# Expert-tile streaming in the MoE phase: operand loads divided between the sync and scalar queues

A Trainium2 kernel in raw Bass, reviewed for correctness before it was run.

## The reference

~~~python
import numpy as np
import jax
import jax.numpy as jnp
def _softmax(x, axis=-1):
    return jax.nn.softmax(x, axis=axis)
def _gelu(x):
    return jax.nn.gelu(x, approximate=True)
def _silu(x):
    return jax.nn.silu(x)
def _sigmoid(x):
    return jax.nn.sigmoid(x)
def _layernorm(x, axis=-1, eps=1e-05):
    m = jnp.mean(x, axis=axis, keepdims=True)
    v = jnp.var(x, axis=axis, keepdims=True)
    return (x - m) / jnp.sqrt(v + eps)
def _scatter_add(tgt, idx, src, axis=0):
    return tgt.at[idx].add(src)
def _segment_sum(src, seg, n):
    return jax.ops.segment_sum(src, seg, n)
kernel_name = 'mk_gps_d1_gnn_r8_3ffd64'
def setup_inputs(seed: int=0):
    np.random.seed(seed)
    _w = jnp.asarray
    def _rec_inputs():
        import jax
        import jax.numpy as jnp
        _gk = jax.random.key(seed)
        x = -0.0002117 + 1 * jax.random.normal(jax.random.fold_in(_gk, 1), (6250, 256), jnp.float32)
        _s = jax.random.randint(jax.random.fold_in(_gk, 2), (50000,), 0, 6250, jnp.int32)
        _d = jax.random.randint(jax.random.fold_in(_gk, 3), (50000,), 0, 6250, jnp.int32)
        _loop = jnp.arange(6250, dtype=jnp.int32)
        src = jnp.concatenate([_s, _d, _loop])
        dst = jnp.concatenate([_d, _s, _loop])
        _o = jnp.argsort(dst, stable=True)
        src = src[_o]
        dst = dst[_o]
        edge_weight = jax.random.uniform(jax.random.fold_in(_gk, 12), (106250,), jnp.float32, 0.0, 1)
        return (x, src, dst, edge_weight)
    x, src, dst, edge_weight = _rec_inputs()
    def _L0_gnn_setup():
        import jax, jax.numpy as jnp
        import numpy as np
        N_NODES = 12500
        N_EDGES = 200000
        D_IN = 256
        D_OUT = 256
        key = jax.random.key(seed)
        k1, k2, k3, k4, k5 = jax.random.split(key, 5)
        x = jax.random.normal(k1, (N_NODES, D_IN), dtype=jnp.float32)
        edge_src = jax.random.randint(k2, (N_EDGES,), 0, N_NODES, dtype=jnp.int32)
        edge_dst = jax.random.randint(k3, (N_EDGES,), 0, N_NODES, dtype=jnp.int32)
        edge_val = jax.random.uniform(k4, (N_EDGES,), dtype=jnp.float32)
        stdv = 1.0 / np.sqrt(D_OUT)
        weight = jax.random.uniform(k5, (D_IN, D_OUT), dtype=jnp.float32, minval=-stdv, maxval=stdv)
        return {'x': x, 'edge_src': edge_src, 'edge_dst': edge_dst, 'edge_val': edge_val, 'weight': weight}
    _L0_gnn_all = _L0_gnn_setup()
    _L0_gnn_in = {k: v for k, v in _L0_gnn_all.items() if k in ('weight',)}
    del _L0_gnn_all
    def _L0_mix_setup():
        import jax, jax.numpy as jnp
        import numpy as np
        HEADS = 8
        DIM_HEAD = 64
        EPS = 1e-05
        def _inst_norm_lastdim(t):
            mu = jnp.mean(t, axis=-1, keepdims=True)
            var = jnp.mean(jnp.square(t - mu), axis=-1, keepdims=True)
            return (t - mu) * jax.lax.rsqrt(var + EPS)
        key = jax.random.key(seed)
        k1, k2, k3, k4 = jax.random.split(key, 4)
        b, n, dim = (4, 1024, 256)
        inner = HEADS * DIM_HEAD
        x = jax.random.normal(k1, (b, n, dim), dtype=jnp.float32)
        Wqkv = jax.random.normal(k2, (3 * inner, dim), dtype=jnp.float32) * (1.0 / np.sqrt(dim))
        Wout = jax.random.normal(k3, (dim, inner), dtype=jnp.float32) * (1.0 / np.sqrt(inner))
        bout = jax.random.normal(k4, (dim,), dtype=jnp.float32) * 0.01
        return {'x': x, 'Wqkv': Wqkv, 'Wout': Wout, 'bout': bout}
    _L0_mix_all = _L0_mix_setup()
    _L0_mix_in = {k: v for k, v in _L0_mix_all.items() if k in ('Wqkv', 'Wout', 'bout')}
    del _L0_mix_all
    def _L0_ffn_setup():
        import jax, jax.numpy as jnp
        import numpy as np
        B, S, H, F, E, K = (8, 512, 256, 512, 16, 2)
        EPS = 1e-05
        key = jax.random.key(seed)
        ks = jax.random.split(key, 9)
        sc = 0.02
        return {'x': jax.random.normal(ks[0], (B, S, H), dtype=jnp.float32), 'gate_w': jax.random.normal(ks[1], (H, E), dtype=jnp.float32) * sc, 'gate_b': jnp.zeros((E,), dtype=jnp.float32), 'w1': jax.random.normal(ks[2], (E, H, F), dtype=jnp.float32) * sc, 'b1': jnp.zeros((E, F), dtype=jnp.float32), 'w2': jax.random.normal(ks[3], (E, F, H), dtype=jnp.float32) * sc, 'b2': jnp.zeros((E, H), dtype=jnp.float32), 'gamma': jnp.ones((H,), dtype=jnp.float32), 'beta': jnp.zeros((H,), dtype=jnp.float32)}
    _L0_ffn_all = _L0_ffn_setup()
    _L0_ffn_in = {k: v for k, v in _L0_ffn_all.items() if k in ('gate_w', 'gate_b', 'w1', 'b1', 'w2', 'b2', 'gamma', 'beta')}
    del _L0_ffn_all
    return {'x': x, 'src': src, 'dst': dst, 'edge_weight': edge_weight, 'L0_gnn_weight': _L0_gnn_in['weight'], 'L0_mix_Wqkv': _L0_mix_in['Wqkv'], 'L0_mix_Wout': _L0_mix_in['Wout'], 'L0_mix_bout': _L0_mix_in['bout'], 'L0_ffn_gate_w': _L0_ffn_in['gate_w'], 'L0_ffn_gate_b': _L0_ffn_in['gate_b'], 'L0_ffn_w1': _L0_ffn_in['w1'], 'L0_ffn_b1': _L0_ffn_in['b1'], 'L0_ffn_w2': _L0_ffn_in['w2'], 'L0_ffn_b2': _L0_ffn_in['b2'], 'L0_ffn_gamma': _L0_ffn_in['gamma'], 'L0_ffn_beta': _L0_ffn_in['beta']}
def reference(x, src, dst, edge_weight, L0_gnn_weight, L0_mix_Wqkv, L0_mix_Wout, L0_mix_bout, L0_ffn_gate_w, L0_ffn_gate_b, L0_ffn_w1, L0_ffn_b1, L0_ffn_w2, L0_ffn_b2, L0_ffn_gamma, L0_ffn_beta):
    import jax
    import jax.numpy as jnp
    def _L0_gnn_ref(x, edge_src, edge_dst, edge_val, weight):
        import jax, jax.numpy as jnp
        import numpy as np
        N_NODES = 12500
        N_EDGES = 200000
        D_IN = 256
        D_OUT = 256
        msgs = x[edge_src] * edge_val[:, None]
        agg = jax.ops.segment_sum(msgs, edge_dst, num_segments=x.shape[0])
        return agg @ weight
    def _L0_mix_ref(x, Wqkv, Wout, bout):
        import jax, jax.numpy as jnp
        import numpy as np
        HEADS = 8
        DIM_HEAD = 64
        EPS = 1e-05
        def _inst_norm_lastdim(t):
            mu = jnp.mean(t, axis=-1, keepdims=True)
            var = jnp.mean(jnp.square(t - mu), axis=-1, keepdims=True)
            return (t - mu) * jax.lax.rsqrt(var + EPS)
        b, n, dim = x.shape
        qkv = jnp.einsum('bnc,fc->bnf', x, Wqkv)
        q, k, v = jnp.split(qkv, 3, axis=-1)
        def to_heads(t):
            return t.reshape(b, n, HEADS, DIM_HEAD).transpose(0, 2, 1, 3)
        q, k, v = (to_heads(q), to_heads(k), to_heads(v))
        k = _inst_norm_lastdim(k)
        v = _inst_norm_lastdim(v)
        dots = jnp.einsum('bhnd,bhne->bhde', k, v)
        out = jnp.einsum('bhnd,bhde->bhne', q, dots) / n
        out = out.transpose(0, 2, 1, 3).reshape(b, n, HEADS * DIM_HEAD)
        return jnp.einsum('bnf,cf->bnc', out, Wout) + bout
    def _L0_ffn_ref(x, gate_w, gate_b, w1, b1, w2, b2, gamma, beta):
        import jax, jax.numpy as jnp
        import numpy as np
        B, S, H, F, E, K = (8, 512, 256, 512, 16, 2)
        EPS = 1e-05
        gate_logits = x @ gate_w + gate_b
        topk_vals, topk_idx = jax.lax.top_k(gate_logits, K)
        topk_w = jax.nn.softmax(topk_vals, axis=-1)
        h = jax.nn.relu(jnp.einsum('bsh,ehf->bsef', x, w1) + b1)
        expert_out = jnp.einsum('bsef,efh->bseh', h, w2) + b2
        sel = jnp.take_along_axis(expert_out, topk_idx[:, :, :, None], axis=2)
        moe = jnp.sum(topk_w[..., None] * sel, axis=2)
        y = x + moe
        mu = jnp.mean(y, axis=-1, keepdims=True)
        var = jnp.var(y, axis=-1, keepdims=True)
        return (y - mu) / jnp.sqrt(var + EPS) * gamma + beta
    xn = _layernorm(x, axis=-1)
    x = x + _L0_gnn_ref(xn, src, dst, edge_weight, L0_gnn_weight) + _L0_mix_ref(xn[None], L0_mix_Wqkv, L0_mix_Wout, L0_mix_bout)[0]
    x = x + _L0_ffn_ref(_layernorm(x, axis=-1)[None], L0_ffn_gate_w, L0_ffn_gate_b, L0_ffn_w1, L0_ffn_b1, L0_ffn_w2, L0_ffn_b2, L0_ffn_gamma, L0_ffn_beta)[0]
    return x
_drawn_inputs = setup_inputs
def setup_inputs(seed=0):
    import zlib
    import numpy as np
    out = dict(_drawn_inputs(seed))
    spreads = {'L0_ffn_gate_b': (0.0, 0.317),
     'L0_ffn_b1': (0.0, 0.8),
     'L0_ffn_b2': (0.0, 0.302),
     'L0_ffn_gamma': (1.0, 0.2),
     'L0_ffn_beta': (0.0, 0.1)}
    factors = {'L0_mix_bout': 8.0}
    for name, (base, spread) in spreads.items():
        noise = np.random.default_rng([zlib.crc32(name.encode()), seed]).standard_normal(out[name].shape)
        drawn = base * np.exp(spread * noise) if base else spread * noise
        out[name] = jnp.asarray(drawn.astype(out[name].dtype))
    for name, factor in factors.items():
        out[name] = (out[name] * factor).astype(out[name].dtype)
    return out
~~~

## The kernel before

This version passed the check below.

Parts that the change does not touch are left out, as marked.

~~~python
from contextlib import ExitStack
import concourse.bass as bass
from concourse import mybir
F32 = mybir.dt.float32
I32 = mybir.dt.int32
U32 = mybir.dt.uint32
ALU = mybir.AluOpType
ACT = mybir.ActivationFunctionType
AX = mybir.AxisListType
P = 128
N = 6250
D = 256
KD = D // P
CH = 7
NC = 7
NT = NC * CH
NP = NT * P
PADDED = NP - N
HEADS, DH = 8, 64
INNER = HEADS * DH
NJ = INNER // P
EPS = 1e-5
EDGES = 106250
GT = 4
BG = 2 * CH
BT = BG * GT
NB = -(-EDGES // (BT * P))
NG = NB * BG
ET = NB * BT
RING = 14
SEL = 8
W = 128
GW = 448
NW = NP // GW
E, F = 16, 512
FC = F // P
TS = 256
NS = (2 * N + E * (TS - 1)) // TS
NS += NS % 2
SLOTS = NS * TS
ZR = -(-(SLOTS + TS) // (NC * P))
XROWS = NC * ZR * P
assert NB == 2 * NC + 1 and BT % RING == 0 and BT % SEL == 0
W1ROW = KD * F + FC
W2ROW = FC * D
LEAD = BG
def gps_layer(nc, x, src, dst, first_dst, edge_w, gnn_w, wkv, wq, wout, bout, gate_w, gate_b,
              w1b, w2, b2, gamma, beta, out):
    table = nc.dram_tensor("normed_rows", (NP, D), F32, kind="Internal").ap()
    xs = nc.dram_tensor("rows_by_slot", (XROWS, D), F32, kind="Internal").ap()
    ys = nc.dram_tensor("results_by_slot", (SLOTS + TS, D), F32, kind="Internal").ap()
    with ExitStack() as ctx:
        def sb(name, shape, dt=F32):
            return ctx.enter_context(nc.sbuf_tensor(name, shape, dt))
        def sem(name):
            return ctx.enter_context(nc.semaphore(name))
        def sems(name, n):
            return [sem(f"{name}{i}") for i in range(n)]
        X2 = sb("X2", [P, NT, D])
        aggT = sb("aggT", [P, KD, NP])
        ring = sb("ring", [P, RING, D])
        S = sb("S", [P, SEL, W])
# ... lines 63 to 66 left out
        M = sb("M", [P, KD, D])
# ... lines 68 to 106 left out
        sidx = sb("sidx", [P, 2, CH], I32)
        etab = sb("etab", [1, NS], I32)
        small = sb("small", [P, 160])
        flag = sb("flag", [1, 1], I32)
# ... lines 111 to 113 left out
        def take(n):
            at[0] += n
            return late[:, at[0] - n:at[0]]
        w1_sb = [take(W1ROW) for _ in range(2)]
        w2_sb = [take(W2ROW) for _ in range(2)]
        b2_sb = [take(D) for _ in range(2)]
        xg = [take(2 * D).rearrange("p (h d) -> p h d", h=2) for _ in range(2)]
        xgT = [take(2 * D).rearrange("p (k t) -> p k t", k=KD) for _ in range(2)]
        hT = [take(FC * TS).rearrange("p (f t) -> p f t", f=FC) for _ in range(2)]
        yo = [take(2 * D).rearrange("p (h d) -> p h d", h=2) for _ in range(2)]
        R = E * NT
# ... lines 125 to 132 left out
        ps = ctx.enter_context(nc.psum_tensor("ps", [P, 8, 512], F32))
# ... lines 134 to 198 left out
        exp_done = sem("exp_done")
        slots_done = sem("slots_done")
        zero_out = sem("zero_out")
        sidx_done = sem("sidx_done")
        row_ready = sem("row_ready")
        scattered = sems("scattered", CH)
        w1_in = sems("w1_in", 2)
        w2_in = sems("w2_in", 2)
        xg_in = sems("xg_in", 2)
        xg_turned = sem("xg_turned")
        xg_copied = sem("xg_copied")
        l1_done = sem("l1_done")
        relu_done = sem("relu_done")
        l2_done = sem("l2_done")
        y_done = sem("y_done")
        ys_out = sems("ys_out", 2)
        cidx_done = sem("cidx_done")
# ... lines 216 to 225 left out
        dve_past = sem("dve_past")
        LEADERS = {"tensor": [group_done, gen_done, tile_turned, kv_done, dots_done, gnn_done, gate_done, y_turned,
                              mix_done, xg_turned, l1_done, l2_done],
                   "vector": [group_added, k_scaled, kv_var_done, mix_added, y_copied, logit_done, y_done, x2_done,
                              gen_added],
                   "scalar": [v_copied, kv_squared, turned_copied, xg_copied, relu_done]}
        ahead = {s for group in LEADERS.values() for s in group}
        def wait(eng, s, n):
            eng.wait_ge(s, n + LEAD if s in ahead else n)
        def start_counters(eng, names):
            for s in names:
                eng.sem_inc(s, LEAD)
        def prior(j):
            return 1 if j == 0 else 2
        def chunks(eng, first, last, body):
            with eng.Fori(first, last) as c:
                body(c)
        CONSTS = [(wkv_sb[:, :, :], wkv), (wq_sb[:, :, :], wq), (wout_sb[:, :, :], wout),
                  (gnn_sb[:, :, :], gnn_w), (ew[:, :], edge_w),
                  (gate_sb[:, :, :], gate_w), (dstrel[:, :].bitcast(I32), dst),
                  (base_i[:, :], first_dst.to_broadcast([P, NG])),
                  (bout_b[:, :], bout.to_broadcast([P, D])), (gamma_b[:, :], gamma.to_broadcast([P, D])),
                  (beta_b[:, :], beta.to_broadcast([P, D])), (gb_b[:, :], gate_b.to_broadcast([P, E]))]
        N_CONSTS = 16 * len(CONSTS)
        block = ctx.enter_context(nc.Block())
        @block.sync
        def _(sp):
            def load_x(c):
                for j in range(CH):
                    if not isinstance(c, int):
                        sp.wait_ge(x_in[j], 16 * c)
                    q = c * CH + j
                    sp.dma_start(X2[:, bass.ds(q, 1), :].rearrange("p a d -> p (a d)"),
                                 x[bass.ds(q * P, P), :]).then_inc(x_in[j], 16)
            load_x(0)
            for o, i in CONSTS:
                sp.dma_start(o, i).then_inc(consts_in, 16)
            chunks(sp, 1, NC, load_x)
            def store_table(c):
                sp.wait_ge(normed, CH * c + CH)
                sp.dma_start(table[bass.ds(c * (CH * P), CH * P), :].rearrange("(j p) d -> p j d", p=P),
                             X2[:, bass.ds(c * CH, CH), :]).then_inc(table_out, 16)
            chunks(sp, 0, NC, store_table)
            sp.wait_ge(table_out, 16 * NC)
            def load_tile(c, j, mix):
                q = c * CH + j
                wait(sp, tile_turned, q - CH + 1 + (NT if mix else 0))
                sp.dma_start(tile_in[:, j, :], table[bass.ds(q * P, P), :]).then_inc(tile_loaded[j], 16)
                if mix:
                    wait(sp, mix_added, q - CH + 1)
                    sp.dma_start(X2[:, bass.ds(q, 1), :].rearrange("p a d -> p (a d)"),
                                 x[bass.ds(q * P, P), :]).then_inc(x_again[j], 16)
            chunks(sp, 0, NC, lambda c: [load_tile(c, j, False) for j in range(CH)])
            chunks(sp, 0, NC, lambda c: [load_tile(c, j, True) for j in range(CH)])
            sp.wait_ge(flag_ready, 1)
            bad = sp.value_load(flag[0:1, 0:1], min_val=0, max_val=P)
            with sp.If(bad > 0):
                with sp.Fori(0, NG) as g:
                    wait(sp, gen_done, g * NW)
                    sp.dma_start(idx_gen[:, :], src[:, bass.ds(g * GT, GT)]).then_inc(gen_idx_in, 16)
            sp.wait_ge(slots_done, 1)
            def load_tiles(i):
                for s in range(2):
                    j = 2 * i + s
                    e = sp.value_load(etab[0:1, bass.ds(j, 1)], min_val=0, max_val=E - 1)
                    wait(sp, relu_done, j - 1)
                    sp.dma_start(w1_sb[s], w1b[bass.ds(e, 1)].rearrange("a p w -> (a p) w")).then_inc(w1_in[s], 16)
                    if isinstance(i, int):
                        if s == 0:
                            for q in range(CH):
                                sp.wait_ge(scattered[q], 32 * NC)
                    wait(sp, xg_turned, j - 1)
                    sp.dma_start(xg[s], xs[bass.ds(j * TS, TS), :].rearrange("(h p) d -> p h d", p=P)).then_inc(xg_in[s], 16)
                    wait(sp, l2_done, j - 1)
                    wait(sp, y_done, j - 1)
                    sp.dma_start(w2_sb[s], w2[bass.ds(e, 1)].rearrange("a p w -> (a p) w")).then_inc(w2_in[s], 16)
                    sp.dma_start(b2_sb[s], b2[bass.ds(e, 1), :].to_broadcast([P, D])).then_inc(w2_in[s], 16)
            load_tiles(0)
            chunks(sp, 1, NS // 2, load_tiles)
            def store_out(c):
                for j in range(CH):
                    q = c * CH + j
                    sp.wait_ge(f_done, q + 1)
                    sp.dma_start(out[bass.ds(q * P, P), :], tile_in[:, j, :]).then_inc(f_out[j], 16)
            chunks(sp, 0, NC, store_out)
            for j in range(CH):
                sp.wait_ge(f_out[j], 16 * NC)
        @block.gpsimd
        def _(pool):
            pool.memset(ones[:], 1.0).then_inc(pool_consts, 1)
            pool.memset(eps_t[:], EPS).then_inc(pool_consts, 1)
            pool.memset(aggT[:, :, :], 0.0).then_inc(pool_consts, 1)
            pool.memset(bd[:, :, :], 0.0).then_inc(pool_consts, 1)
            pool.memset(zeros[:], 0.0).then_inc(pool_consts, 1)
            pool.iota(iota[:], [[1, GW]], base=0, channel_multiplier=0, allow_small_or_imprecise_dtypes=True).then_inc(pool_consts, 1)
            pool.wait_ge(pool_consts, 1)
            pool.affine_select(out=ident[:], in_=ones[:], compare_op=ALU.is_equal, fill=0.0, base=0,
                               pattern=[[-1, P]], channel_multiplier=1).then_inc(pool_consts, 1)
            pool.affine_select(out=upper[:], in_=ones[:], compare_op=ALU.is_gt, fill=0.0, base=0,
                               pattern=[[1, P]], channel_multiplier=-1).then_inc(pool_consts, 1)
            pool.iota(small[:, 128:129], [[0, 1]], base=0, channel_multiplier=1,
                      allow_small_or_imprecise_dtypes=True).then_inc(pool_consts, 1)
            pool.wait_ge(table_out, 16 * NC)
            def gather_block(b):
                for m in range(BT):
                    if m % (BT // 2) == 0:
                        pool.wait_ge(idx_in[m // (BT // 2)], 16 * (b + 1))
                    if (m - RING) // GT != (m - 1 - RING) // GT:
                        wait(pool, group_done, b * BG + (m - RING) // GT + 1)
                    if m % (BT // 2) == 0 or (m - RING) // GT != (m - 1 - RING) // GT:
                        pool.sem_inc(pool_past)
                    pool.indirect_dma_start(
                        out=ring[:, m % RING, :], out_offset=None, in_=table,
                        in_offset=bass.IndirectOffsetOnAxis(ap=idx[:, m // (BT // 2), m % (BT // 2):m % (BT // 2) + 1], axis=0),
                    ).then_inc(gathered[m % RING], 16)
            chunks(pool, 0, NB, gather_block)
            pool.wait_ge(flag_ready, 1)
            bad = pool.value_load(flag[0:1, 0:1], min_val=0, max_val=P)
            with pool.If(bad > 0):
                with pool.Fori(0, NG) as g:
                    pool.wait_ge(gen_idx_in, 16 * (g + 1))
                    wait(pool, group_done, NG)
                    pool.sem_inc(pool_past)
                    for t in range(GT):
                        pool.indirect_dma_start(
                            out=ring[:, t, :], out_offset=None, in_=table,
                            in_offset=bass.IndirectOffsetOnAxis(ap=idx_gen[:, t:t + 1], axis=0),
                        ).then_inc(gen_gathered[t], 16)
            pool.wait_ge(zero_out, 16 * (NC + 1))
            def scatter(c):
                pool.wait_ge(sidx_done, c + 1)
                for j in range(CH):
                    pool.wait_ge(row_ready, c * CH + j + 1)
                    pool.sem_inc(pool_past)
                    for k in range(2):
                        pool.indirect_dma_start(
                            out=xs, out_offset=bass.IndirectOffsetOnAxis(ap=sidx[:, k, j:j + 1], axis=0),
                            in_=tile_in[:, j, :], in_offset=None).then_inc(scattered[j], 16)
            chunks(pool, 0, NC, scatter)
            for s in range(2):
                pool.wait_ge(ys_out[s], 16 * (NS // 2))
            def pick(c):
# ... lines 368 to 378 left out
        def _(act):
# ... lines 380 to 403 left out
            def zero_slots(b):
                act.dma_start(xs[bass.ds(b * (ZR * P), ZR * P), :].rearrange("(p a) d -> p a d", p=P),
                              zeros[:].unsqueeze(1).to_broadcast([P, ZR, D])).then_inc(zero_out, 16)
            act.dma_start(ys[SLOTS:SLOTS + TS, :].rearrange("(p a) d -> p a d", p=P),
                          zeros[:].unsqueeze(1).to_broadcast([P, TS // P, D])).then_inc(zero_out, 16)
            def kv_tile(b, j, first):
                q = b * CH + j
                if j == 2:
                    zero_slots(b)
                if j == 4:
                    load_idx(b + 1, 0)
                if j == 0 and not first:
                    load_idx(b, 1)
                wait(act, kv_done, q - prior(j) + 1)
                copy_turned(q, j)
                if not (first and j == 0):
                    kv_root(q - 1, (j - 1) % CH)
                wait(act, kv_done, q + 1)
                wait(act, kv_var_done, q)
                act.activation(sq[:, :], wide[j % 2], ACT.Square).then_inc(kv_squared, 1)
                wait(act, dots_done, q - prior(j) + 1)
                act.copy(vs[:, j % 2, :], wide[j % 2][:, INNER:]).then_inc(v_copied, 1)
            for j in range(CH):
                kv_tile(0, j, True)
            chunks(act, 1, NC, lambda b: [kv_tile(b, j, False) for j in range(CH)])
            kv_root(NT - 1, CH - 1)
            act.wait_ge(t1_done, 1)
            act.copy(T1[:, :, :], wide[0].rearrange("p (j d) -> p j d", j=NJ)).then_inc(t1_copied, 1)
            act.wait_ge(m_done, 1)
            act.copy(M[:, :, :], wide[1][:, 0:KD * D].rearrange("p (k d) -> p k d", k=KD)).then_inc(m_copied, 1)
            def mix_tile(b, j):
                q = b * CH + j
                if j == 4:
                    load_idx(b + NC + 1, 0)
                if j == 0:
                    load_idx(b + NC, 1)
                wait(act, mix_done, q - prior(j) + 1)
                copy_turned(NT + q, j)
            chunks(act, 0, NC, lambda b: [mix_tile(b, j) for j in range(CH)])
            load_idx(NB - 1, 1)
            act.wait_ge(agg_final, 1)
            def gate_chunk(c):
                for j in range(CH):
                    q = c * CH + j
                    wait(act, gnn_done, q - prior(j) + 1)
                    act.copy(aT[:, j % 2, :].rearrange("p (k n) -> p k n", k=KD),
                             aggT[:, :, bass.ds(q * P, P)]).then_inc(agg_staged, 1)
                act.wait_ge(y_stats, c + 1)
                act.activation(rstd[:, bass.ds(c * CH, CH)], mv[:, bass.ds(c * CH, CH), 1], ACT.Sqrt,
                               bias=eps_t[:]).then_inc(y_std, 1)
                act.wait_ge(y_rstd, c + 1)
                for j in range(CH):
                    q = c * CH + j
                    wait(act, y_turned, q - prior(j) + 1)
                    act.activation(yt[:, j % 2, :], X2[:, bass.ds(q, 1), :], ACT.Identity,
                                   bias=nmr[:, bass.ds(q, 1)], scale=rstd[:, bass.ds(q, 1)]).then_inc(y_normed, 1)
            chunks(act, 0, NC, gate_chunk)
            act.wait_ge(exp_in, 1)
            act.activation(prob[:, 1, :], prob[:, 1, :], ACT.Exp).then_inc(exp_done, 1)
            def rows_chunk(c):
                for j in range(CH):
                    q = c * CH + j
                    if isinstance(c, int):
                        wait(act, tile_turned, 2 * NT)
                    else:
                        act.wait_ge(scattered[j], 32 * c)
                    act.activation(tile_in[:, j, :], X2[:, bass.ds(q, 1), :], ACT.Identity,
                                   bias=nmr[:, bass.ds(q, 1)], scale=rstd[:, bass.ds(q, 1)]).then_inc(row_ready, 1)
            rows_chunk(0)
            chunks(act, 1, NC, rows_chunk)
            def xg_copy(j, s):
                wait(act, xg_turned, j + 1)
                act.copy(xgT[s], ps[:, 2 + s, :].rearrange("p (k t) -> p k t", k=KD)).then_inc(xg_copied, 1)
            def moe_act(i, last=False):
                for s in range(2):
                    j = 2 * i + s
                    wait(act, l1_done, j + 1)
                    wait(act, l2_done, j - 1)
                    for f in range(FC):
                        r = act.activation(hT[s][:, f, :], wide[s][:, f * TS:(f + 1) * TS], ACT.Relu,
                                           bias=w1_sb[s][:, KD * F + f:KD * F + f + 1])
                    r.then_inc(relu_done, 1)
                    if not (last and s == 1):
                        xg_copy(j + 1, 1 - s)
                    store_y(j - 1, 1 - s, isinstance(i, int) and i == 0 and s == 0)
            def store_y(j, s, skip=False):
                if skip:
                    return
                wait(act, y_done, j + 1)
                act.dma_start(ys[bass.ds(j * TS, TS), :].rearrange("(h p) d -> p h d", p=P), yo[s]).then_inc(ys_out[s], 16)
            xg_copy(0, 0)
            moe_act(0)
            chunks(act, 1, NS // 2 - 1, moe_act)
            moe_act(NS // 2 - 1, last=True)
            store_y(NS - 1, 1)
            def out_chunk(c):
                for j in range(CH):
                    q = c * CH + j
                    if isinstance(c, int):
                        act.wait_ge(scattered[j], 32 * NC)
                    else:
                        act.wait_ge(f_out[j], 16 * c)
                    act.activation(tile_in[:, j, :], X2[:, bass.ds(q, 1), :], ACT.Identity,
                                   bias=nmr[:, bass.ds(q, 1)], scale=rstd[:, bass.ds(q, 1)]).then_inc(y_again, 1)
                act.wait_ge(f_stats, c + 1)
                act.activation(small[:, 8:8 + CH], small[:, 16:16 + CH], ACT.Sqrt, bias=eps_t[:]).then_inc(f_std, 1)
                act.wait_ge(f_rstd, c + 1)
                for j in range(CH):
                    act.activation(tile_in[:, j, :], tile_in[:, j, :], ACT.Identity,
                                   bias=small[:, 32 + j:33 + j], scale=small[:, 24 + j:25 + j]).then_inc(f_normed, 1)
            out_chunk(0)
            chunks(act, 1, NC, out_chunk)
        @block.vector
        def _(dve):
            start_counters(dve, LEADERS["vector"])
            def stats_chunk(c):
                for j in range(CH):
                    dve.wait_ge(x_in[j], 16 * (c + 1))
                    dve.sem_inc(dve_past)
                    dve.bn_stats(bn[:, j, :], X2[:, bass.ds(c * CH + j, 1), :].rearrange("p a d -> p (a d)"))
                dve.drain()
                for j in range(CH):
                    dve.bn_aggr(mvc[:, j, :], bn[:, j, :])
                dve.drain()
                dve.tensor_copy(mv[:, bass.ds(c * CH, CH), :], mvc[:, :, :]).then_inc(stats_done, 1)
                dve.wait_ge(std_done, c + 1)
                cols = bass.ds(c * CH, CH)
                dve.reciprocal(rstd[:, cols], rstd[:, cols])
                dve.drain()
                dve.scalar_tensor_tensor(out=nmr[:, cols], in0=mv[:, cols, 0], scalar=-1.0, in1=rstd[:, cols],
                                         op0=ALU.mult, op1=ALU.mult).then_inc(rstd_done, 1)
            chunks(dve, 0, NC, stats_chunk)
            dve.wait_ge(consts_in, N_CONSTS)
            dve.wait_ge(pool_consts, 9)
            dve.tensor_copy(base_f[:], base_i[:])
            dve.tensor_copy(dstrel[:, :], dstrel[:, :].bitcast(I32))
            dve.drain()
            dve.tensor_scalar(base_f[:], base_f[:], float(NP - W), None, ALU.min)
            dve.drain()
            dve.tensor_copy(base_i[:], base_f[:])
            d3 = dstrel[:, :].rearrange("p (g t) -> p g t", t=GT)
            dve.tensor_tensor(d3, d3, base_f[:, :].unsqueeze(2).to_broadcast([P, NG, GT]), ALU.subtract)
            dve.drain()
            dve.tensor_reduce(small[:, 0:1], dstrel[:, :], AX.X, ALU.max)
            dve.tensor_reduce(small[:, 1:2], dstrel[:, :], AX.X, ALU.min)
            dve.drain()
            dve.tensor_scalar(small[:, 2:3], small[:, 0:1], float(W), None, ALU.is_ge)
            dve.tensor_scalar(small[:, 3:4], small[:, 1:2], 0.0, None, ALU.is_lt)
            dve.drain()
            dve.tensor_tensor(small[:, 4:5], small[:, 2:3], small[:, 3:4], ALU.max).then_inc(bad_found, 1)
            dve.wait_ge(bad_counted, 1)
            dve.tensor_copy(flag[:, :], ps[0:1, 3, 0:1]).then_inc(flag_ready, 1)
            w3 = wkv_sb[:, :, :].rearrange("p k (h d) -> p (k h) d", d=DH)
            m3 = sq[:, 0:KD * 2 * HEADS]
            dve.tensor_reduce(m3, w3, AX.X, ALU.add)
            dve.drain()
            dve.tensor_scalar(m3, m3, 1.0 / DH, None, ALU.mult)
            dve.drain()
            dve.tensor_tensor(w3, w3, m3.unsqueeze(2).to_broadcast([P, KD * 2 * HEADS, DH]), ALU.subtract)
            dve.drain().then_inc(dve_consts, 1)
            def select(b, g):
# ... lines 565 to 570 left out
            def add_group(b, g):
                G = b * BG + g
                start = dve.value_load(base_i[0:1, bass.ds(G, 1)], min_val=0, max_val=NP - W)
                wait(dve, group_done, G + 1)
                wait(dve, group_added, G)
# ... lines 576 to 582 left out
            def kv_recip(q, j):
# ... lines 584 to 589 left out
                dve.tensor_tensor(ks[:, j % 2, :].rearrange("p (h d) -> p h d", d=DH),
                                  wide[j % 2][:, 0:INNER].rearrange("p (h d) -> p h d", d=DH),
                                  kv_s[:, j % 2, :].unsqueeze(2).to_broadcast([P, HEADS, DH]),
                                  ALU.mult).then_inc(k_scaled, 1)
            def kv_step(b, j, first):
                q = b * CH + j
                head = first and j == 0
                select(b, 2 * j)
                if not head:
                    add_group(b if j else b - 1, (2 * j - 1) % BG)
                    kv_stats(q - 1, (j - 1) % CH)
                select(b, 2 * j + 1)
                add_group(b, 2 * j)
                if not head:
                    kv_recip(q - 1, (j - 1) % CH)
            for j in range(CH):
                kv_step(0, j, True)
            chunks(dve, 1, NC, lambda b: [kv_step(b, j, False) for j in range(CH)])
            kv_stats(NT - 1, CH - 1)
            kv_recip(NT - 1, CH - 1)
# ... lines 610 to 632 left out
            dve.wait_ge(flag_ready, 1)
            bad = dve.value_load(flag[0:1, 0:1], min_val=0, max_val=P)
            with dve.If(bad > 0):
                dve.memset(aggT[:, :, :], 0.0)
                dve.drain()
                with dve.Fori(0, NG) as g:
                    dve.tensor_tensor(dst_gen, dstrel[:, bass.ds(g * GT, GT)],
                                      base_f[:, bass.ds(g, 1)].to_broadcast([P, GT]), ALU.add)
                    dve.drain()
                    with dve.Fori(0, NW) as v:
# ... lines 643 to 710 left out
            for k, H in enumerate((H1, H2)):
                dve.tensor_tensor(H, iota_e, slot_f[:, k, 0:NT].unsqueeze(1).to_broadcast([P, E, NT]), ALU.is_equal)
            dve.tensor_scalar(small[:, 131:132], pad, -1.0, 1.0, ALU.mult, ALU.add)
            dve.drain()
# ... lines 715 to 733 left out
            cnt_i = small[:, 96:112].bitcast(I32)
            dve.tensor_scalar(cnt_i, cnt, float(TS - 1), None, ALU.add)
            dve.drain()
            shift = TS.bit_length() - 1
            dve.tensor_scalar(cnt_i, cnt_i, shift, None, ALU.arith_shift_right)
            dve.drain()
# ... lines 740 to 745 left out
            dve.drain()
            dve.scalar_tensor_tensor(out=adj, in0=adj, scalar=float(TS), in1=cnt, op0=ALU.mult, op1=ALU.subtract)
            dve.tensor_tensor(scan, scan, tot, ALU.subtract)
            dve.drain()
            dve.tensor_tensor(pos, scan, adj.unsqueeze(2).to_broadcast([P, E, NT]), ALU.add)
            dve.drain()
            for a in range(2):
# ... lines 753 to 770 left out
            jj = top[:, :, :].rearrange("p a b -> p (a b)")[0:1, 0:NS]
            dve.tensor_tensor(cmp_t[0:1], iota[0:1, 0:NS].unsqueeze(2).to_broadcast([1, NS, E]),
                              aend[0:1].unsqueeze(1).to_broadcast([1, NS, E]), ALU.is_ge)
            dve.drain()
            dve.tensor_reduce(jj, cmp_t[0:1], AX.X, ALU.add)
            dve.drain()
            dve.tensor_scalar(etab[:, :], jj, float(E - 1), None, ALU.min)
            dve.wait_ge(exp_done, 1)
            dve.tensor_scalar(prob[:, 0, :], prob[:, 1, :], 1.0, None, ALU.add)
# ... lines 780 to 782 left out
            dve.tensor_tensor(prob[:, 1, :], prob[:, 1, :], prob[:, 0, :], ALU.mult)
            dve.drain().then_inc(slots_done, 1)
            def slots_chunk(c):
                if not isinstance(c, int):
                    for j in range(CH):
                        dve.wait_ge(scattered[j], 32 * c)
                dve.tensor_copy(sidx[:, :, :], slot_f[:, :, bass.ds(c * CH, CH)]).then_inc(sidx_done, 1)
            slots_chunk(0)
            chunks(dve, 1, NC, slots_chunk)
            def moe_y(j, s, skip=False):
                if skip:
                    return
                wait(dve, l2_done, j + 1)
                dve.wait_ge(w2_in[s], 32 * (j // 2 + 1) if isinstance(j, int) else 16 * (j + 2 - s))
                dve.tensor_tensor(yo[s], aggps_y[s], b2_sb[s].unsqueeze(1).to_broadcast([P, 2, D]), ALU.add).then_inc(y_done, 1)
            aggps_y = [ps[:, i, :].rearrange("p (h d) -> p h d", h=2) for i in range(2)]
            def moe_dve(i):
                for s in range(2):
                    if not isinstance(i, int):
                        dve.wait_ge(ys_out[s], 16 * i)
                    moe_y(2 * i + s, s)
            moe_dve(0)
            chunks(dve, 1, NS // 2, moe_dve)
            for j in range(CH):
                dve.wait_ge(scattered[j], 32 * NC)
            dve.tensor_copy(sidx[:, :, :], slot_f[:, :, 0:CH]).then_inc(cidx_done, 1)
            def out_chunk(c):
# ... lines 810 to 848 left out
        def _(pe):
            start_counters(pe, LEADERS["tensor"])
            def edge_group(b, g):
                pe.wait_ge(selected, b * BG + g + 1)
                wait(pe, group_added, b * BG + g - 1)
                for t in range(GT):
                    m = g * GT + t
                    pe.wait_ge(gathered[m % RING], 16 * (b * (BT // RING) + m // RING + 1))
                    for f in range(KD):
                        mm = pe.matmul(aggps[g % 2][:, f * W:(f + 1) * W], ring[:, m % RING, f * P:(f + 1) * P],
                                       S[:, m % SEL, :], start=(t == 0 and f == 0), stop=(t == GT - 1),
                                       skip_group_check=True)
                mm.then_inc(group_done, 1)
# ... lines 862 to 876 left out
            def dots(q, j, first):
                wait(pe, k_scaled, q + 1)
                wait(pe, v_copied, q + 1)
                for a in range(NJ):
                    mm = pe.matmul(dotps[:, a, :], vs[:, j % 2, a * P:(a + 1) * P], ks[:, j % 2, a * P:(a + 1) * P],
                                   start=(first and a == 0), stop=False, skip_group_check=True)
                mm.then_inc(dots_done, 1)
            def kv_step(b, j, first):
# ... lines 885 to 888 left out
                kv_mm(q, j)
                if not (first and j == 0):
                    dots(q - 1, (j - 1) % CH, first and j == 1)
            pe.wait_ge(pool_consts, 9)
            pe.wait_ge(bad_found, 1)
            pe.matmul(ps[:, 3, 0:1], ones[:], small[:, 4:5], start=True, stop=True).then_inc(bad_counted, 1)
            pe.wait_ge(dve_consts, 1)
            for j in range(CH):
                kv_step(0, j, True)
            chunks(pe, 1, NC, lambda b: [kv_step(b, j, False) for j in range(CH)])
            dots(NT - 1, CH - 1, False)
            pe.wait_ge(bd_done, 2)
            for a in range(NJ):
# ... lines 902 to 925 left out
            pe.wait_ge(flag_ready, 1)
            bad = pe.value_load(flag[0:1, 0:1], min_val=0, max_val=P)
            with pe.If(bad > 0):
                with pe.Fori(0, NG) as g:
# ... lines 930 to 973 left out
            def xg_turn(j, s):
                pe.wait_ge(xg_in[s], 16 * (j // 2 + 1) if isinstance(j, int) else 8 * (j + 2 - s))
                wait(pe, xg_copied, j - 1)
                for h in range(2):
                    for k in range(KD):
                        mm = pe.transpose(ps[:, 2 + s, k * TS + h * P:k * TS + (h + 1) * P],
                                          xg[s][:, h, k * P:(k + 1) * P], ident[:])
                mm.then_inc(xg_turned, 1)
            def layer1(j, s):
                wait(pe, xg_copied, j + 1)
                wait(pe, relu_done, j - 1)
                pe.wait_ge(w1_in[s], 16 * (j // 2 + 1) if isinstance(j, int) else 8 * (j + 2 - s))
                for f in range(FC):
                    for k in range(KD):
                        mm = pe.matmul(wide[s][:, f * TS:(f + 1) * TS],
                                       w1_sb[s][:, k * F + f * P:k * F + (f + 1) * P], xgT[s][:, k, :],
                                       start=(k == 0), stop=(k == KD - 1))
                mm.then_inc(l1_done, 1)
            def layer2(j, s):
                wait(pe, relu_done, j + 1)
                wait(pe, y_done, j - 1)
                pe.wait_ge(w2_in[s], 32 * (j // 2 + 1) if isinstance(j, int) else 16 * (j + 2 - s))
                for h in range(2):
                    for f in range(FC):
                        mm = pe.matmul(ps[:, s, h * D:(h + 1) * D], hT[s][:, f, h * P:(h + 1) * P],
                                       w2_sb[s][:, f * D:(f + 1) * D], start=(f == 0), stop=(f == FC - 1))
                mm.then_inc(l2_done, 1)
            def moe(i, last=False):
                for s in range(2):
                    j = 2 * i + s
                    layer1(j, s)
                    if not (last and s == 1):
                        xg_turn(j + 1, 1 - s)
                    if not (isinstance(i, int) and i == 0 and s == 0):
                        layer2(j - 1, 1 - s)
            xg_turn(0, 0)
            moe(0)
            chunks(pe, 1, NS // 2 - 1, moe)
            moe(NS // 2 - 1, last=True)
            layer2(NS - 1, 1)
def kernel(x, src, dst, edge_weight, L0_gnn_weight, L0_mix_Wqkv, L0_mix_Wout, L0_mix_bout,
# ... lines 1015 to 1019 left out
    def pad(a, n, value):
        a = np.asarray(a)
        return np.concatenate([a, np.full((n - len(a),) + a.shape[1:], value, a.dtype)])
    def by_partition(w):
        w = np.asarray(w)
        return np.ascontiguousarray(w.reshape(-1, P, w.shape[1]).transpose(1, 0, 2))
    n_edges = ET * P
    src_p, dst_p = pad(src, n_edges, 0), pad(dst, n_edges, N - 1)
# ... lines 1028 to 1032 left out
    arrays = {
# ... lines 1034 to 1042 left out
        "w1b": np.concatenate([w1, b1], axis=2),
        "w2": np.asarray(L0_ffn_w2).reshape(E, FC, P, D).transpose(0, 2, 1, 3).reshape(E, P, W2ROW),
        "b2": np.asarray(L0_ffn_b2),
        "gamma": np.asarray(L0_ffn_gamma).reshape(1, D), "beta": np.asarray(L0_ffn_beta).reshape(1, D),
    }
    nc = bacc.Bacc("TRN2", target_bir_lowering=False, num_devices=1)
    feed, args = {}, {}
    for name, a in arrays.items():
        a = np.ascontiguousarray(a)
        feed[f"in_{name}"] = a
        args[name] = nc.dram_tensor(f"in_{name}", a.shape, mybir.dt.from_np(a.dtype), kind="ExternalInput").ap()
    args["out"] = nc.dram_tensor("result", (NP, D), F32, kind="ExternalOutput").ap()
    gps_layer(nc, **args)
    r = run_bass_kernel_spmd(nc, [feed], core_ids=[0])
    return r.results[0]["result"][:N]
~~~

## The change

In the MoE loop the sync queue issued every load of a tile in one chain, so the next tile's rows and first-layer weights sat behind waits for the second layer of an earlier tile. The change leaves only the gathered rows `xg` and the first-layer weights `w1_sb` on sync, rows first. The second-layer weights and bias move to the scalar queue, which already waits for the same tile's result in order to store it. Scalar reads the expert number from `etab` itself and loads one tile ahead, with tile 0 loaded before the loop.

~~~diff
--- before.py
+++ after.py
@@ -287,20 +287,14 @@
             def load_tiles(i):
                 for s in range(2):
                     j = 2 * i + s
                     e = sp.value_load(etab[0:1, bass.ds(j, 1)], min_val=0, max_val=E - 1)
+                    wait(sp, xg_turned, j - 1)
+                    sp.dma_start(xg[s], xs[bass.ds(j * TS, TS), :].rearrange("(h p) d -> p h d", p=P)).then_inc(xg_in[s], 16)
                     wait(sp, relu_done, j - 1)
                     sp.dma_start(w1_sb[s], w1b[bass.ds(e, 1)].rearrange("a p w -> (a p) w")).then_inc(w1_in[s], 16)
-                    if isinstance(i, int):
-                        if s == 0:
-                            for q in range(CH):
-                                sp.wait_ge(scattered[q], 32 * NC)
-                    wait(sp, xg_turned, j - 1)
-                    sp.dma_start(xg[s], xs[bass.ds(j * TS, TS), :].rearrange("(h p) d -> p h d", p=P)).then_inc(xg_in[s], 16)
-                    wait(sp, l2_done, j - 1)
-                    wait(sp, y_done, j - 1)
-                    sp.dma_start(w2_sb[s], w2[bass.ds(e, 1)].rearrange("a p w -> (a p) w")).then_inc(w2_in[s], 16)
-                    sp.dma_start(b2_sb[s], b2[bass.ds(e, 1), :].to_broadcast([P, D])).then_inc(w2_in[s], 16)
+            for q in range(CH):
+                sp.wait_ge(scattered[q], 32 * NC)
             load_tiles(0)
             chunks(sp, 1, NS // 2, load_tiles)
             def store_out(c):
                 for j in range(CH):
@@ -484,14 +478,23 @@
                                            bias=w1_sb[s][:, KD * F + f:KD * F + f + 1])
                     r.then_inc(relu_done, 1)
                     if not (last and s == 1):
                         xg_copy(j + 1, 1 - s)
-                    store_y(j - 1, 1 - s, isinstance(i, int) and i == 0 and s == 0)
-            def store_y(j, s, skip=False):
-                if skip:
-                    return
+                    if not (isinstance(i, int) and j == 0):
+                        store_y(j - 1, 1 - s)
+                    if not (last and s == 1):
+                        load_w2(j + 1, 1 - s)
+            def load_w2(j, s):
+                e = act.value_load(etab[0:1, bass.ds(j, 1)], min_val=0, max_val=E - 1)
+                wait(act, l2_done, j - 1)
+                wait(act, y_done, j - 1)
+                act.dma_start(w2_sb[s], w2[bass.ds(e, 1)].rearrange("a p w -> (a p) w")).then_inc(w2_in[s], 16)
+                act.dma_start(b2_sb[s], b2[bass.ds(e, 1), :].to_broadcast([P, D])).then_inc(w2_in[s], 16)
+            def store_y(j, s):
                 wait(act, y_done, j + 1)
                 act.dma_start(ys[bass.ds(j * TS, TS), :].rearrange("(h p) d -> p h d", p=P), yo[s]).then_inc(ys_out[s], 16)
+            act.wait_ge(slots_done, 1)
+            load_w2(0, 0)
             xg_copy(0, 0)
             moe_act(0)
             chunks(act, 1, NS // 2 - 1, moe_act)
             moe_act(NS // 2 - 1, last=True)
~~~

## The check

The check is the build for the chip, then a run in the instruction-level simulator with its race detector on. The run must end, and the outputs must be finite and agree with the reference within bounds. The ways it can end:

A. it passes
B. a data race: two accesses to the same memory (SBUF, PSUM or DRAM) that nothing orders, a PSUM bank conflict among them
C. a semaphore race: a wait that different increments can meet, or an increment or clear that is not ordered with a wait and can change what the wait sees
D. deadlock or hang: instructions wait on each other for ever, whether the build finds the cycle, the simulator stops, or the run times out
E. NaN or inf turns up in an output or on the way
F. wrong values: finite, but they differ from the reference by more than the check allows
G. a read of memory that was never written or still holds another tile's data, or an access out of bounds
H. the build refuses the kernel: no space, an operand or instruction that the hardware rules do not allow, or a check of the builder such as low-precision accumulation
I. the chip stops the program with an error

## The review, before the run

**Deadlock over the scalar queue (highest risk).** Scalar now feeds layer 2 and also waits on it.
- At tile j it runs relu(j), `xg_copy(j + 1)`, `store_y(j - 1)`, `load_w2(j + 1)`.
- PE runs layer1(j), xg_turn(j+1), layer2(j-1).
- layer2(j-1) needs w2 of tile j-1, which scalar issued at its trip j-2. It also needs relu(j-1), which scalar has passed.
- `load_w2(j + 1)` waits for counts j on `l2_done` and `y_done`. `store_y(j - 1)` has just waited for `y_done` at j, so the new waits hold scalar no longer.
- Start: `load_w2(0, 0)` waits for -1 + 14 = 13, and the leaders start at 14. `load_w2(1, 1)` waits for 14. Both pass.
- layer2(0) comes after xg_turn(2), which needs `xg_copied` at 1. Scalar has given that before it blocks in `store_y(0)`. There is no cycle.

**Trip counts.** NS = 16580 // 256 = 64.
- Tile 0 is loaded before the loop. Trips j = 0..62 load tiles 1..63, and the last trip is guarded by `last and s == 1`.
- Each slot gets 32 tiles of 32 increments on `w2_in[s]`, 1024 in all.
- PE and vector wait for 32 per tile. In the loop, layer2(2i-1, 1) waits for 16·(2i-1+2-1) = 32i, which is i tiles in slot 1.
- Stores: j = 0 is skipped, trips 1..63 store tiles 0..62, and the tail stores 63. `ys_out` still reaches 16·32 per slot.

**Reuse of `w2_sb` and `b2_sb`.** PE reads w2 and vector reads b2. The load of tile j into the slot of j-2 waits for `l2_done` and `y_done` at j-1, exactly the waits sync made. Both consumers have then passed their `w2_in` waits, so increments of two tiles never mix on one semaphore. Each wait needs the full count of both transfers.

**Reuse of `xg` and `w1_sb`.** Sync has lost the second-layer waits, so it can run further ahead.
- `xg[s]` is read only by the PE transposes, and `wait(sp, xg_turned, j - 1)` covers tile j-2.
- `w1_sb[s]` is read by layer 1 and as the relu bias. `wait(sp, relu_done, j - 1)` covers both, since relu follows `l1_done`.
- The same waits order the increments of `xg_in` and `w1_in` after PE's previous wait.
- Putting xg ahead of w1 adds no cycle: xg(j) needs xg_turn(j-2), which PE issues before layer1(j-2).

**`xs`.** The seven waits `sp.wait_ge(scattered[q], 32 * NC)` now stand before `load_tiles(0)`. Every read still follows all 14 scatters per semaphore. The scatter depends on pool, vector and scalar, none of which waits for sync here.

**`etab` on scalar.** Vector writes it before `dve.drain().then_inc(slots_done, 1)`. Scalar makes `act.wait_ge(slots_done, 1)` before its first `value_load`, and nothing writes it later. `exp_done` and the row chunks precede that wait, so `slots_done` cannot depend on it.

**Early w2 load (least trust).** w2 of tile 0 used to follow the last scatter. Now it follows only `slots_done` and scalar's row chunks, so it can land while the last scatter runs.
- `w2_sb` lies in the `late` area, whose definition is left out.
- Routing temporaries are finished at `slots_done`. `w1_sb` in the same area was already loaded after that one wait.
- What remains live, `slot_f`, `sidx` and `tile_in` among others, is used by or after the scatter. `slot_f` is read again after the MoE, so it cannot share these bytes.

**Build.** Scalar already issues transfers at loop-dependent offsets. `value_load` is used on the other four engines. The Trainium skill's "DMA: Bandwidth & Descriptors" puts plain transfers from SP and ACT on the same hardware path, so the broadcast b2 load carries over. Extra registers in scalar's loop are a small risk.

**Numerics, layouts, PSUM.** Operands, shapes, banks and matmul flags are unchanged.

Chances: A 88, B 3, C 2, D 2, E 0, F 1, G 1, H 3, I 0.

Forecast: A.

## The result

The version passed the check.

## Which parts matter

Each of these was run through the same check:

- the change without its part at lines 291 to 302 (from `wait(sp, relu_done, j - 1)`) of the kernel before: failed with a data race ("RaceCondition: Single-core race (core 0) / WRITE(aggT) without proper synchronization with prior op WRITE(aggT) that updates w2_in0 to 16, but this WRITE only waited on w2_in0 >= 0. Both are SDMA packets (numbered per (queue, engine) ring, over the whole run, in the order their producers registered them): prior is packets on HWDGE queue of Activation (qActDynamicHW) engines 0,1,2,3,4,5,6,7,8,9,10,11,12,13,14,15 (#38 on engine 0); current is packets on HWDGE queue of SP (qSPDynamicHW) engines 0,1,2,3,4,5,6,7,8,9,10,11,12,13,14,15 (#217 on engine 0): diffe")
- the change without its part at lines 488 to 494 (from `store_y(j - 1, 1 - s, isinstance(i, int) and i == 0 and s == 0)`) of the kernel before: deadlocked ("DeadlockException: Deadlock detected! / simulate(): machine quiescent with 37 timeline(s) still parked — deadlock: /   core 0 I-1076: parked on SemWait { wait: SyncWait { sync_type: semaphore, id: 219, ant_name: Some("ys_out0"), wait_mode: sem_ge_imm, wait_value: Some(512), wait_reg: None }, receive_overhead_ns: 8 }")

## Why

The change moves the writes of `w2_sb` and `b2_sb` from sync to scalar. It holds because scalar becomes their only writer, keeps both old waits, and loads early enough not to wait on itself.

**One writer for each weight slot.** `load_w2` carries over `wait(act, l2_done, j - 1)` and `wait(act, y_done, j - 1)`. They cover tile j-2, the last user of the slot: PE reads `w2_sb` and vector reads `b2_sb`.

The run that kept the old sync block had two writers. It failed with a race between a write on Activation's queue that "updates w2_in0 to 16" and one on SP's queue that had "only waited on w2_in0 >= 0". So the sync loads had to go. The message calls the memory `aggT`, so these slots share its bytes.

**A load for every tile.** Without the scalar part nothing increments `w2_in`, and the run deadlocked. The printed timeline waits for `ys_out0` at 512. That is pool's `pool.wait_ge(ys_out[s], 16 * (NS // 2))` with NS = 64; vector's largest printed `ys_out` wait is 16·31 = 496.

The rest of the chain is counted from the code:
- Pool stands after its scatter loop and waits for scalar's slot-0 stores.
- Scalar, at j = 1, has passed relu(1) and `xg_copy(2)` and stands in `store_y(0)`, waiting for vector's `y_done`.
- Vector stands in its first `moe_y`, waiting for `l2_done`.
- PE has passed layer1(1) and xg_turn(2) and stands in layer2(0), waiting for `w2_in[0]` at 32, which nobody raises.

**No self-wait on scalar.** At tile j scalar runs `store_y(j - 1)`, then `load_w2(j + 1)`. That store needs layer2(j-1), whose weights scalar issued two tile steps earlier, at j-2, or before the loop for tile 0. If tile j's weights were loaded only after `store_y(j)`, scalar would wait for a result that needs a load behind it in its own stream (not run).

**Counts.** Tile 0 is loaded ahead and trips 0 to 62 load tiles 1 to 63. Each slot gets 32 tiles of two transfers, 1024 in all. In the loop, layer2(2i-1, 1) waits for 32i and layer2(2i, 0) for 32(i+1). The tail layer2(63, 1) waits for 1024.

**Scatter before gathered rows.** `xg` now goes first in `load_tiles`, so the waits `sp.wait_ge(scattered[q], 32 * NC)` had to move ahead of the first `xg` load; they now stand above `load_tiles(0)`. Left after the first w1 load, they would let tile 0 read `xs` while rows are still being scattered (not run).

**Sync running further ahead.** `wait(sp, xg_turned, j - 1)` and `wait(sp, relu_done, j - 1)` still protect `xg` and `w1_sb`. Sync runs in order, so xg(j) also stands behind w1(j-1), which waits for relu(j-3). PE turns xg(j) only after layer1(j-1), which itself waits for relu(j-3). No cycle arises.

**Scalar's read of `etab`.** Vector writes it before `dve.drain().then_inc(slots_done, 1)`, and `act.wait_ge(slots_done, 1)` precedes the first `value_load`. Scalar's later row chunks already wait for `scattered`, which follows `sidx_done` and hence `slots_done`. Whether that indirect order alone would satisfy the detector was not run.

**Not settled.** No run isolates the moved scatter waits, the swap of xg and w1, or the `slots_done` wait. The definition of `late` is left out, so the safety of loading tile 0's weights during the last scatter rests on the pass. Nothing printed shows whether the change is faster.

## On a chip

The pass says nothing about speed: the Trainium skill's "DMA: Bandwidth & Descriptors" says transfers issued from sync and scalar run on the same 16 engines and that spreading them saves only issue time. That issue work now falls on the engine that also runs the ReLU and the copies; no timing or chip run is shown.

## The review in hindsight

The forecast was right. The deciding step was walking PE and scalar in code order: "layer2(j-1) needs w2 of tile j-1, which scalar issued at its trip j-2", together with the start values and the total of 1024 per slot. The finding that the load makes "exactly the waits sync made" settled the reuse of the slots.

"Putting xg ahead of w1 adds no cycle" was also right. Within a tile the swap puts w1(j) behind the wait of xg(j) for xg_turn(j-2), and w1(j)'s own wait for relu(j-2) already implies that turn. That xg(j) stands behind w1(j-1) is not new: in the old order it stood behind w1(j) as well.

It gave least trust to tile 0's early weight load and argued from what stays live. The race message later named the memory as `aggT`, which the printed lines could not show.

## What to carry to other kernels

When a load moves from one queue to another, check that the old issuer is gone and the new one covers every tile: here a kept sender raced, and a missing one deadlocked. Carry the reuse waits with the load, and count increments per slot over the prologue, the loop and the guarded last trip. If the new issuer also waits for results made from that load, place the load ahead of that wait in its own program order.
